# A change to a kernel

A Trainium2 kernel in raw Bass. Each change is traced through the code before it is run; then its result is given, and at the end why.

## The inputs

From the reference program:

~~~python
kernel_name = 'mk_gnn_resnorm_d4_gnn_r8_589de8'
~~~

The reference program's inputs, by name, type and shape:

~~~text
x: float32 [6250, 128]
src: int32 [206250]
dst: int32 [206250]
edge_weight: float32 [206250]
edge_weight1: float32 [206250, 1]
L0_gnn_query_kernel: float32 [128, 128]
L0_gnn_query_bias: float32 [128]
L0_gnn_key_kernel: float32 [128, 128]
L0_gnn_key_bias: float32 [128]
L0_gnn_kernel: float32 [128, 128]
L0_gnn_bias: float32 [128]
L1_gnn_theta_w: float32 [128, 128]
L1_gnn_phi_w: float32 [128, 128]
L1_gnn_fc1_w: float32 [128, 128]
L1_gnn_bn0_g: float32 [128]
L1_gnn_bn0_b: float32 [128]
L1_gnn_bn1_g: float32 [128]
L1_gnn_bn1_b: float32 [128]
L2_gnn_W: float32 [128, 128]
L2_gnn_b: float32 [128]
L2_gnn_gamma: float32 [128]
L2_gnn_beta: float32 [128]
L3_gnn_W1: float32 [128, 128]
L3_gnn_b1: float32 [128]
L3_gnn_W2: float32 [128, 128]
L3_gnn_b2: float32 [128]
~~~

## The kernel

This version passes the check below. Parts that the changes do not touch are left out, as marked.

~~~python
from contextlib import ExitStack
import concourse.bass as bass
from concourse import mybir
F32 = mybir.dt.float32
BF16 = mybir.dt.bfloat16
I32 = mybir.dt.int32
U32 = mybir.dt.uint32
ALU = mybir.AluOpType
ACT = mybir.ActivationFunctionType
AX = mybir.AxisListType.X
P = 128
D = 128
H = 8
# ... lines 14 to 16 left out
U = 4
EPS = 1e-5
FAR = 1.0e6
class Shapes:
    def __init__(self, nodes, edges):
        self.N, self.E = nodes, edges
        self.NB = -(-nodes // P)
        self.NB1 = (self.NB + 2) // 2 * 2
        self.PAD = self.NB * P
        self.ZROW = self.NB1 * P - 1
        self.SPARE = self.NB
class Sorted:
    def __init__(self, s, loops):
        self.T = -(-s.E // P)
        self.LT = s.NB if loops else 0
# ... lines 32 to 34 left out
        ng = (s.E + self.LT * P) // GE + s.NB
        self.NGS = -(-ng // U) * U
        self.GMIN = (s.E + self.LT * P) // GE // U * U
# ... lines 38 to 40 left out
        self.eng, self.sem, self.n = eng, sem, 0
# ... lines 42 to 56 left out
            def _(pool):
                for s in taken:
                    pool.sem_clear(s)
# ... lines 60 to 62 left out
    def sb(name, cols, dt=F32, parts=P):
        return ctx.enter_context(nc.sbuf_tensor(name, [parts, cols], dt))
    def ps(name, cols, dt=F32):
        return ctx.enter_context(nc.psum_tensor(name, [P, cols], dt))
    def sem(name, own=False):
        if own:
            return k["sems"].ctx.enter_context(nc.semaphore(name))
        taken.append(k["sems"].take(name))
        return taken[-1]
# ... lines 72 to 75 left out
        sb, ps, sem = scope(nc, ctx, k)
# ... lines 77 to 83 left out
            def _(pool):
                nc.gpsimd.iota(fi[:, :], pattern=[[1, P]], base=0, channel_multiplier=0).then_inc(iota_done, 1)
                nc.gpsimd.iota(pi[:, :], pattern=[[1, 1]], base=0, channel_multiplier=1).then_inc(iota_done, 1)
                nc.gpsimd.iota(fw[:, :], pattern=[[1, P], [0, 8]], base=0, channel_multiplier=0).then_inc(iota_done, 1)
# ... lines 88 to 102 left out
                c.go(nc.vector.tensor_scalar(k["before"][:, 3 * P:], ff[:, :], col, None, ALU.is_lt))
                c.step(nc.vector.tensor_scalar(k["after"][:, :], ff[:, :], col, None, ALU.is_gt))
# ... lines 105 to 116 left out
def phase_sort_input(nc, s, z, k, a, key_in, other_in, weight_in, tag):
    with ExitStack() as ctx:
        sb, ps, sem = scope(nc, ctx, k)
# ... lines 120 to 133 left out
        cleared, loaded, stored = sem("cleared"), sem("loaded"), sem("stored")
# ... lines 135 to 152 left out
        with nc.Block() as block:
            @block.sync
            def _(sp):
                sp.wait_ge(cleared, 2 if wf is None else 3)
# ... lines 157 to 175 left out
            def _(pool):
                if not z.LT:
                    return
                nc.gpsimd.iota(li[:, :].rearrange("q (c l) -> q c l", l=P), pattern=[[P * P, z.C], [1, P]],
                               base=-z.T * P, channel_multiplier=P).then_inc(loop_iota, 1)
            @block.vector
            def _(dve):
                c = Chain(dve, step)
                nc.vector.memset(ki[:, :], s.PAD).then_inc(cleared, 1)
                nc.vector.memset(oi[:, :], 0).then_inc(cleared, 1)
                if wf is not None:
                    nc.vector.memset(wf[:, :], 0.0).then_inc(cleared, 1)
# ... lines 188 to 258 left out
def phase_histogram(nc, s, z, k, a, tag):
    with ExitStack() as ctx:
        sb, ps, sem = scope(nc, ctx, k)
# ... lines 262 to 268 left out
        with nc.Block() as block:
            @block.vector
            def _(dve):
                for u in range(2):
                    dve.sem_inc(used[u], 1)
                with dve.Fori(1, n + 1) as i:
# ... lines 275 to 283 left out
            def _(pe):
                nc.tensor.matmul(hist[:, :], k["zero"][:, :], k["zero"][:, 0:s.NB1], start=True, stop=False)
                with pe.Fori(1, n + 1) as i:
                    for u in range(2):
                        pe.wait_ge(made[u], i)
                        for j in range(8):
                            last = nc.tensor.matmul(hist[:, :], of_tile(lo1[u], j), of_tile(hi1[u], j), start=False, stop=False)
                        last.then_inc(used[u], 1)
                nc.tensor.matmul(hist[:, :], k["zero"][:, :], k["zero"][:, 0:s.NB1], start=False, stop=True).then_inc(hist_done, 1)
def phase_offsets(nc, s, z, k, a, L, tag):
    with ExitStack() as ctx:
        sb, ps, sem = scope(nc, ctx, k)
# ... lines 296 to 307 left out
        step, sums, gid_done, diag_done, spread = (sem(x) for x in ("off_step", "sums", "gid_done", "diag_done", "spread"))
        with nc.Block() as block:
            @block.gpsimd
            def _(pool):
                nc.gpsimd.iota(gid_i[:, :], pattern=[[P, z.GC]], base=0, channel_multiplier=1).then_inc(gid_done, 1)
            @block.sync
            def _(sp):
                if z.LT:
                    sp.wait_ge(far_set, 1)
                    sp.dma_start(a["rows"][0:z.NGS * GE, :].rearrange("(p m) c -> p (m c)", p=P), far[:, :]).then_inc(far_out, 16)
                    sp.wait_ge(far_out, 16)
            @block.tensor
            def _(pe):
                nc.tensor.matmul(p1[:, 0:NB1], k["ones"][:, :], a["counts"][:, :], start=True, stop=True)
                nc.tensor.matmul(p1[:, NB1:2 * NB1], k["after"][:, :], a["counts"][:, :], start=True, stop=True).then_inc(sums, 1)
                pe.wait_ge(diag_done, 1)
                for dst, at in ((pb, 0), (po, z.GC)):
                    for c in range(z.GC):
                        last = nc.tensor.matmul(dst[:, c * P:(c + 1) * P], k["ones"][:, :],
                                                diag[:, (at + c) * P:(at + c + 1) * P], start=True, stop=True)
                last.then_inc(spread, 1)
            @block.vector
            def _(dve):
# ... lines 331 to 333 left out
                dve.wait_ge(sums, 1)
# ... lines 335 to 341 left out
                c.step(nc.vector.memset(gc[:, s.NB:], 0.0))
                c.step(nc.vector.tensor_tensor_scan(gend[:, :], k["ones"][:, 0:NB1], gc[:, :], 0.0, ALU.mult, ALU.add))
                c.step(nc.vector.tensor_scalar(m[:, 0:1], gend[:, NB1 - 1:NB1], float(U - 1), None, ALU.add))
# ... lines 345 to 353 left out
                c.step(nc.vector.memset(shift[:, s.NB:], float(z.rows)))
                dve.wait_ge(gid_done, 1)
                c.step(nc.vector.tensor_copy(gid[:, :], gid_i[:, :]))
                for q in range(z.GC):
                    c.step(nc.vector.tensor_scalar(m[:, 0:s.NB], gend[:, 0:s.NB], gid[:, q:q + 1], None, ALU.is_le))
                    c.step(nc.vector.tensor_reduce(gb[:, q:q + 1], m[:, 0:s.NB], AX, ALU.add))
# ... lines 360 to 373 left out
                c.step(nc.vector.tensor_copy(L["block"][:, :], pb[0:1, 0:z.NGS]))
def phase_positions(nc, s, z, k, a, tag):
    with ExitStack() as ctx:
        sb, ps, sem = scope(nc, ctx, k)
# ... lines 378 to 393 left out
        S = {n: [sem(f"{n}{h}") for h in lots] for n in ("krow_in", "oh_turned", "oh_copied", "looked", "counted", "summed", "pos_ready", "ranked")}
# ... lines 395 to 398 left out
        def if_needed(eng):
            if z.LT:
                return ExitStack()
            return eng.If(eng.value_load(a["disorder"][0:1, 0:1], min_val=0, max_val=z.rows) > 0)
        with nc.Block() as block:
            @block.sync
            def _(sp):
                with if_needed(sp), sp.Fori(1, n + 2) as i:
                    for h in lots:
                        sp.wait_ge(S["ranked"][h], i)
                        src = a["keyrow"][bass.ds((i - 1) * 16 * P + h * 4 * P, 4 * P)]
                        sp.dma_start(krow[h][:, :], src.rearrange("(o l) -> o l", o=1).broadcast_to([P, 4 * P])).then_inc(S["krow_in"][h], 16)
            @block.vector
            def _(dve):
# ... lines 413 to 427 left out
                def place(i, h):
# ... lines 429 to 434 left out
                    nc.vector.tensor_tensor(sel[v][:, :].rearrange("p (j b) -> p j b", j=4), look[v][:, :].rearrange("p (j b) -> p j b", j=4),
                                            hi1[h // 2][:, :].rearrange("p (b t) -> p t b", t=8)[:, v * 4:v * 4 + 4, :], ALU.mult
                                            ).then_inc(S["summed"][h], 1)
                    dve.wait_ge(S["summed"][h], i * 3 - 2)
                    nc.vector.tensor_reduce(base[v][:, :], sel[v][:, :].rearrange("p (j b) -> p j b", j=4), AX, ALU.add
                                            ).then_inc(S["summed"][h], 1)
                    dve.wait_ge(S["summed"][h], i * 3 - 1)
                    dve.wait_ge(S["ranked"][h], i + 1)
                    nc.vector.tensor_tensor(base[v][:, :], base[v][:, :], rank[h][:, :], ALU.add).then_inc(S["summed"][h], 1)
                    dve.wait_ge(S["summed"][h], i * 3)
# ... lines 445 to 447 left out
                with if_needed(dve):
# ... lines 449 to 455 left out
                    with dve.Fori(1, n + 1) as i:
# ... lines 457 to 461 left out
            def _(pool):
                with if_needed(pool):
# ... lines 464 to 467 left out
                    with pool.Fori(1, n + 1) as i:
# ... lines 469 to 478 left out
            def _(pe):
                with if_needed(pe), pe.Fori(1, n + 1) as i:
# ... lines 481 to 497 left out
            def _(act):
                with if_needed(act), act.Fori(1, n + 1) as i:
                    for h in lots:
                        act.wait_ge(S["oh_turned"][h], i)
                        nc.scalar.copy(lo1T[h % 2][:, :], tp[h % 2][:, :]).then_inc(S["oh_copied"][h], 1)
def rounds_of(eng, L, z):
    return eng.value_load(L["rounds"][0:1, 0:1], min_val=1, max_val=z.NGS // U)
def phase_lists(nc, s, z, k, a, L, tag):
    with ExitStack() as ctx:
        sb, ps, sem = scope(nc, ctx, k)
# ... lines 508 to 513 left out
        with nc.Block() as block:
            def load_groups(eng, mine, landed):
                n = rounds_of(eng, L, z)
                with eng.Fori(0, n) as i:
                    first = [eng.value_load(a["gfirst"][0:1, bass.ds(i * U + u, 1)], min_val=0, max_val=z.rows) for u in mine]
                    for u, f in zip(mine, first):
                        eng.dma_start(raw[:, bass.ds((i * U + u) * 16, 16)],
# ... lines 521 to 524 left out
            def _(sp):
                sp.wait_ge(raw_clear, 1)
                if z.LT:
                    sp.dma_start(raw[:, :].rearrange("p (g x) -> p g x", x=4 * G),
                                 a["rows"][0:z.NGS * GE, :].rearrange("(g p j) c -> p g (j c)", p=P, j=G)).then_inc(raw_in, 16)
                    sp.wait_ge(raw_in, 16)
                    sp.sem_inc(raw_clear, 2)
                else:
                    load_groups(sp, range(0, U // 2), raw_in)
            @block.scalar
            def _(act):
                if not z.LT:
                    act.wait_ge(raw_clear, 1)
                    load_groups(act, range(U // 2, U), raw_in2)
# ... lines 539 to 561 left out
        def sb(name, cols, dt=F32, parts=P):
            return ctx.enter_context(nc.sbuf_tensor(name + tag, [parts, cols], dt))
# ... lines 564 to 578 left out
        sb, ps, sem = scope(nc, ctx, k)
# ... lines 580 to 582 left out
            def _(sp):
                for dst, src in loads:
                    sp.dma_start(dst, src).then_inc(loaded, 16)
                sp.wait_ge(loaded, 16 * len(loads))
def phase_dense(nc, s, k, src, weights, bias, outs, tag, blocks_out=True):
    F = weights.shape[1]
    with ExitStack() as ctx:
        sb, ps, sem = scope(nc, ctx, k)
# ... lines 591 to 594 left out
        S = {n: [sem(f"d_{n}{u}") for u in range(2)] for n in ("copied", "turned", "xT_ready", "product", "evacuated")}
        n = s.NB1 // 2
        with nc.Block() as block:
            @block.vector
            def _(dve):
# ... lines 600 to 602 left out
                with dve.Fori(1, n + 1) as i:
                    for u in range(2):
                        dve.wait_ge(S["turned"][u], i)
                        nc.vector.tensor_copy(xb[u][:, :], src[:, bass.ds(((i - 1) * 2 + u) * D, D)]).then_inc(S["copied"][u], 1)
# ... lines 607 to 611 left out
            def _(pe):
                with pe.Fori(1, n + 1) as i:
                    for u in range(2):
                        pe.wait_ge(S["copied"][u], i)
# ... lines 616 to 624 left out
            def _(act):
                for u in range(2):
                    act.sem_inc(S["evacuated"][u], 1)
                with act.Fori(1, n + 1) as i:
                    for u in range(2):
                        act.wait_ge(S["product"][u], i + 1)
                        for c0, c1, func, dest in outs:
                            last = nc.scalar.activation(dest((i - 1) * 2 + u), ops[u][:, c0:c1], func)
                        last.then_inc(S["evacuated"][u], 1)
def phase_split(nc, s, k, src, parts, tag):
    with ExitStack() as ctx:
        sb, ps, sem = scope(nc, ctx, k)
# ... lines 637 to 639 left out
            def _(dve):
                c = Chain(dve, step)
                for n, part in enumerate(parts):
                    c.step(nc.vector.tensor_copy(part[:, :], src[:, :]))
                    if n < 2:
                        c.step(nc.vector.tensor_tensor(src[:, :], src[:, :], part[:, :], ALU.subtract))
# ... lines 646 to 649 left out
        sb, ps, sem = scope(nc, ctx, k)
# ... lines 651 to 653 left out
            def _(sp):
                for table, tile, F in pairs:
                    store_table(sp, table, tile, F, stored)
                sp.wait_ge(stored, 16 * len(pairs))
def over_blocks(row, s):
    return row.unsqueeze(1).broadcast_to([P, s.NB1, row.shape[1]])
def blocks(t, f=D):
    return t[:, :].rearrange("p (b f) -> p b f", f=f)
def phase_layernorm(nc, s, k, y, tag):
    with ExitStack() as ctx:
        sb, ps, sem = scope(nc, ctx, k)
        sq, m, sd, rs = sb("ln_sq" + tag, s.NB1 * D), sb("ln_m" + tag, s.NB1), sb("ln_sd" + tag, s.NB1), sb("ln_rs" + tag, s.NB1)
        step, centred, squared, var_ready, sd_ready = sem("ln_step"), sem("ln_centred"), sem("ln_squared"), sem("ln_var"), sem("ln_sd")
        with nc.Block() as block:
            @block.vector
            def _(dve):
                c = Chain(dve, step)
                c.step(nc.vector.tensor_reduce(m[:, :], blocks(y), AX, ALU.add))
                c.step(nc.vector.tensor_scalar(m[:, :], m[:, :], 1.0 / D, None, ALU.mult))
                nc.vector.tensor_tensor(blocks(y), blocks(y), m[:, :].unsqueeze(2).broadcast_to([P, s.NB1, D]),
                                        ALU.subtract).then_inc(centred, 1)
                dve.wait_ge(squared, 1)
                c.step(nc.vector.tensor_reduce(m[:, :], blocks(sq), AX, ALU.add))
# ... lines 677 to 679 left out
                c.step(nc.vector.tensor_tensor(blocks(k["x"]), blocks(y), rs[:, :].unsqueeze(2).broadcast_to([P, s.NB1, D]), ALU.mult))
                c.step(nc.vector.memset(k["x"][:, s.NB * D:], 0.0))
            @block.scalar
            def _(act):
                act.wait_ge(centred, 1)
                nc.scalar.activation(sq[:, :], y[:, :], ACT.Square).then_inc(squared, 1)
                act.wait_ge(var_ready, 1)
                nc.scalar.activation(sd[:, :], m[:, :], ACT.Sqrt).then_inc(sd_ready, 1)
def phase_scores(nc, s, z, k, L, Q, att, table, v_dram, att_dram):
    with ExitStack() as ctx:
        sb, ps, sem = scope(nc, ctx, k)
        R = range(U)
# ... lines 692 to 700 left out
        S = {n: [sem(f"s_{n}{u}") for u in R] for n in
             ("idx_set", "oh_made", "oh_turned", "oh_copied", "q_ready", "prod_made", "att_made", "v_copied", "v_free", "stored")}
        go, cleared, zeroed = sem("s_go"), sem("s_cleared"), sem("s_zeroed")
        with nc.Block() as block:
            @block.gpsimd
            def _(pool):
                n = rounds_of(pool, L, z)
                with pool.Fori(1, n + 1) as i:
                    for u in R:
# ... lines 710 to 712 left out
                        nc.gpsimd.tensor_copy(idx[u][:, :], L["gather"][:, bass.ds(((i - 1) * U + u) * G, G)]).then_inc(S["idx_set"][u], 1)
# ... lines 714 to 719 left out
            def _(dve):
                nc.vector.memset(att[:, :], 0.0).then_inc(cleared, 1)
                dve.wait_ge(cleared, 1)
                n = rounds_of(dve, L, z)
# ... lines 724 to 728 left out
                with dve.Fori(1, n + 1) as i:
                    for u in R:
                        g = (i - 1) * U + u
# ... lines 732 to 735 left out
                        last.then_inc(S["oh_made"][u], 1)
                    for u in R:
                        g = (i - 1) * U + u
# ... lines 739 to 750 left out
            def _(pe):
                n = rounds_of(pe, L, z)
                with pe.Fori(1, n + 1) as i:
                    for u in R:
                        pe.wait_ge(S["oh_made"][u], i)
# ... lines 756 to 760 left out
                    for u in R:
                        b = pe.value_load(L["block"][0:1, bass.ds((i - 1) * U + u, 1)], min_val=0, max_val=s.NB)
# ... lines 763 to 770 left out
            def _(act):
                n = rounds_of(act, L, z)
                for u in R:
                    act.sem_inc(S["v_copied"][u], 1)
                with act.Fori(1, n + 1) as i:
                    for u in R:
                        act.wait_ge(S["oh_turned"][u], i + 1)
                        nc.scalar.copy(ohT[u][:, :], tps[u % 2][:, :]).then_inc(S["oh_copied"][u], 1)
                    for u in R:
                        act.wait_ge(landed[u], i * 16 * G)
                        act.wait_ge(S["v_free"][u], i)
                        nc.scalar.copy(vs[u][:, :].rearrange("p (j c) -> p j c", j=G),
                                       kv[u][:, :].rearrange("p (j c) -> p j c", j=G)[:, :, D:]).then_inc(S["v_copied"][u], 1)
            @block.sync
            def _(sp):
                sp.wait_ge(cleared, 1)
# ... lines 787 to 789 left out
                n = rounds_of(sp, L, z)
                for u in R:
                    sp.sem_inc(S["v_free"][u], 1)
                with sp.Fori(1, n + 1) as i:
                    for u in R:
                        g = (i - 1) * U + u
# ... lines 796 to 805 left out
        sb, ps, sem = scope(nc, ctx, k)
# ... lines 807 to 878 left out
            def _(pe):
                pe.wait_ge(pe1, 1)
                for d in range(2):
                    nc.tensor.transpose(tp[0:H, d * P:(d + 1) * P], ends[:, d * H:(d + 1) * H], k["ident"][:, :])
                    last = nc.tensor.transpose(tp[0:H, (2 + d) * P:(3 + d) * P], whole[:, d * H:(d + 1) * H], k["ident"][:, :])
                last.then_inc(pe2, 1)
                for d in range(2):
                    pe.wait_ge(pe1, 2 + d)
                    nc.tensor.transpose(tp[:, 0:H], carT[0:H, 0:P] if d == 0 else carT[0:H, 2:P + 2],
                                        k["ident"][0:H, 0:H]).then_inc(pe2, 1)
            @block.scalar
            def _(act):
                for h in range(H):
                    act.wait_ge(row_done, h + 1)
                    nc.scalar.activation(a3[:, :, h], a3[:, :, h], ACT.Exp).then_inc(out_, 1)
def phase_messages(nc, s, z, k, L, ex, acc, v_dram):
    M = D + H
    with ExitStack() as ctx:
        sb, ps, sem = scope(nc, ctx, k)
        R = range(U)
        vin = [sb(f"m_v{u}", G * D) for u in R]
# ... lines 900 to 907 stand in the diff
                n = rounds_of(sp, L, z)
                with sp.Fori(1, n + 1) as i:
                    for u in R:
                        sp.wait_ge(S["msg_made"][u], i)
                        sp.dma_start(vin[u][:, :], v_dram[bass.ds(((i - 1) * U + u) * P, P), :]).then_inc(S["v_in"][u], 16)
            @block.vector
            def _(dve):
                nc.vector.memset(acc[:, :], 0.0).then_inc(cleared, 1)
                dve.wait_ge(cleared, 1)
                nc.vector.memset(acc[:, :].rearrange("p (b c) -> p b c", c=M)[:, s.NB:, D:], 1.0).then_inc(chain, 1)
                n = rounds_of(dve, L, z)
                for u in R:
                    dve.sem_inc(S["msg_made"][u], 1)
                    dve.sem_inc(S["summed"][u], 1)
                with dve.Fori(1, n + 1) as i:
                    for u in R:
                        g = (i - 1) * U + u
                        dve.wait_ge(S["summed"][u], i)
                        for j in range(G):
                            last = nc.vector.tensor_scalar(oh[u][:, j * P:(j + 1) * P], k["iota_f"][:, :],
                                                           L["place"][:, bass.ds(g * G + j, 1)], None, ALU.is_equal)
                        last.then_inc(S["oh_made"][u], 1)
                        dve.wait_ge(S["v_in"][u], i * 16)
                        nc.vector.tensor_tensor(
                            msg[u][:, :].rearrange("p (j c) -> p j c", j=G)[:, :, 0:D].rearrange("p j (h d) -> p j h d", h=H),
# ... lines 933 to 943 stand in the diff
                n = rounds_of(act, L, z)
                with act.Fori(1, n + 1) as i:
                    for u in R:
                        act.wait_ge(S["summed"][u], i)
# ... lines 948 to 958 stand in the diff
                            last = nc.tensor.matmul(sps[u][:, :], oh[u][:, j * P:(j + 1) * P], msg[u][:, j * M:(j + 1) * M],
                                                    start=(j == 0), stop=(j == G - 1))
                        last.then_inc(S["summed"][u], 1)
def phase_attention_out(nc, s, k, acc, bias):
    M = D + H
    with ExitStack() as ctx:
        sb, ps, sem = scope(nc, ctx, k)
        den, y = sb("den", s.NB1 * H), sb("y0", s.NB1 * D)
        step = sem("ao_step")
        a3 = acc[:, :].rearrange("p (b c) -> p b c", c=M)
        with nc.Block() as block:
            @block.vector
            def _(dve):
                c = Chain(dve, step)
                c.step(nc.vector.reciprocal(den[:, :].rearrange("p (b h) -> p b h", h=H), a3[:, :, D:]))
                for h in range(H):
                    c.go(nc.vector.tensor_tensor(blocks(y)[:, :, h * HD:(h + 1) * HD], a3[:, :, h * HD:(h + 1) * HD],
                                                 den[:, :].rearrange("p (b h) -> p b h", h=H)[:, :, h:h + 1].broadcast_to([P, s.NB1, HD]),
                                                 ALU.mult))
                dve.wait_ge(step, c.n)
                c.step(nc.vector.tensor_tensor(blocks(y), blocks(y), over_blocks(bias[:, :], s), ALU.add))
                c.step(nc.vector.tensor_tensor(y[:, :], y[:, :], k["x"][:, :], ALU.add))
        phase_layernorm(nc, s, k, y, "0")
def phase_gather_sum(nc, s, z, k, L, table, acc, weighted, tag):
    with ExitStack() as ctx:
        sb, ps, sem = scope(nc, ctx, k)
        R = range(U)
# ... lines 986 to 988 left out
        sps = [ps(f"g_ps{u}" + tag, D) for u in R]
        landed = [sem(f"row_landed{u}" + tag, own=True) for u in R]
        S = {n: [sem(f"g_{n}{u}") for u in R] for n in ("idx_set", "oh_made", "summed", "added")}
        cleared, chain, go = sem("g_cleared"), sem("g_chain"), sem("g_go")
        with nc.Block() as block:
            @block.gpsimd
            def _(pool):
                n = rounds_of(pool, L, z)
                with pool.Fori(1, n + 1) as i:
                    for u in R:
                        pool.wait_ge(S["summed"][u], i)
                        pool.sem_inc(go, 1)
                        nc.gpsimd.tensor_copy(idx[u][:, :], L["gather"][:, bass.ds(((i - 1) * U + u) * G, G)]).then_inc(S["idx_set"][u], 1)
# ... lines 1002 to 1007 left out
            def _(dve):
                nc.vector.memset(acc[:, :], 0.0).then_inc(chain, 1)
                n = rounds_of(dve, L, z)
                for u in R:
                    dve.sem_inc(S["summed"][u], 1)
                with dve.Fori(1, n + 1) as i:
                    for u in R:
                        g = (i - 1) * U + u
                        dve.wait_ge(S["summed"][u], i)
# ... lines 1017 to 1023 left out
                        last.then_inc(S["oh_made"][u], 1)
                    for u in R:
                        b = dve.value_load(L["block"][0:1, bass.ds((i - 1) * U + u, 1)], min_val=0, max_val=s.NB)
                        dve.wait_ge(S["summed"][u], i + 1)
                        dve.wait_ge(chain, (i - 1) * U + u + 1)
                        nc.vector.tensor_tensor(acc[:, bass.ds(b * D, D)], acc[:, bass.ds(b * D, D)], sps[u][:, :], ALU.add
                                                ).then_inc(chain, 1)
            @block.tensor
            def _(pe):
                n = rounds_of(pe, L, z)
                with pe.Fori(1, n + 1) as i:
                    for u in R:
                        pe.wait_ge(S["oh_made"][u], i)
                        pe.wait_ge(landed[u], i * 16 * G)
                        for j in range(G):
                            last = nc.tensor.matmul(sps[u][:, :], oh[u][:, j * P:(j + 1) * P], row[u][:, j * D:(j + 1) * D],
                                                    start=(j == 0), stop=(j == G - 1))
                        last.then_inc(S["summed"][u], 1)
def phase_edge_sums(nc, s, z, k, L, Pn, table, e_dram, stats):
    with ExitStack() as ctx:
        sb, ps, sem = scope(nc, ctx, k)
        R = range(U)
# ... lines 1046 to 1053 left out
        S = {n: [sem(f"e_{n}{u}") for u in R] for n in
             ("idx_set", "oh_made", "oh_turned", "oh_copied", "e_made", "e_copied", "e_free", "stored", "stat")}
        go, cleared = sem("e_go"), sem("e_cleared")
        with nc.Block() as block:
            @block.gpsimd
            def _(pool):
                n = rounds_of(pool, L, z)
                with pool.Fori(1, n + 1) as i:
                    for u in R:
                        pool.wait_ge(S["e_made"][u], i)
                        pool.sem_inc(go, 1)
                        nc.gpsimd.tensor_copy(idx[u][:, :], L["gather"][:, bass.ds(((i - 1) * U + u) * G, G)]).then_inc(S["idx_set"][u], 1)
# ... lines 1066 to 1071 left out
            def _(dve):
                nc.vector.memset(stats[:, :], 0.0).then_inc(cleared, 1)
                dve.wait_ge(cleared, 1)
                n = rounds_of(dve, L, z)
# ... lines 1076 to 1078 left out
                with dve.Fori(1, n + 1) as i:
                    for u in R:
                        g = (i - 1) * U + u
# ... lines 1082 to 1085 left out
                        last.then_inc(S["oh_made"][u], 1)
                    for u in R:
                        dve.wait_ge(S["e_copied"][u], i)
                        nc.vector.bn_stats(stats[:, bass.ds(((i - 1) * U + u) * 6, 6)], es[u][:, :]).then_inc(S["stat"][u], 1)
            @block.tensor
            def _(pe):
                n = rounds_of(pe, L, z)
                for u in R:
                    pe.sem_inc(S["e_made"][u], 1)
                with pe.Fori(1, n + 1) as i:
                    for u in R:
                        pe.wait_ge(S["oh_made"][u], i)
# ... lines 1098 to 1102 left out
                    for u in R:
                        b = pe.value_load(L["block"][0:1, bass.ds((i - 1) * U + u, 1)], min_val=0, max_val=s.NB)
# ... lines 1105 to 1115 left out
            def _(act):
                n = rounds_of(act, L, z)
                for u in R:
                    act.sem_inc(S["e_free"][u], 1)
                with act.Fori(1, n + 1) as i:
                    for u in R:
                        act.wait_ge(S["oh_turned"][u], i + 1)
                        nc.scalar.copy(ohT[u][:, :], tps[u % 2][:, :]).then_inc(S["oh_copied"][u], 1)
                    for u in R:
# ... lines 1125 to 1127 left out
                        nc.scalar.copy(es[u][:, :], eps[u][:, :]).then_inc(S["e_copied"][u], 1)
            @block.sync
            def _(sp):
                n = rounds_of(sp, L, z)
                with sp.Fori(1, n + 1) as i:
                    for u in R:
                        sp.wait_ge(S["e_copied"][u], i)
                        sp.dma_start(e_dram[bass.ds(((i - 1) * U + u) * P, P), :], es[u][:, :]).then_inc(S["stored"][u], 16)
                    for u in R:
                        sp.wait_ge(S["stored"][u], i * 16)
                        sp.sem_inc(S["e_free"][u], 1)
def phase_stats(nc, s, z, k, L, stats, g, b, pad_col, sc, sh, tag):
    with ExitStack() as ctx:
        sb, ps, sem = scope(nc, ctx, k)
# ... lines 1142 to 1175 left out
            def _(act):
                act.wait_ge(ready, 1)
                nc.scalar.activation(sd[:, :], v[:, :], ACT.Sqrt).then_inc(sd_ready, 1)
def phase_fc_stats(nc, s, z, k, L, fcT, sc, sh, e_dram, stats, empty):
    with ExitStack() as ctx:
        sb, ps, sem = scope(nc, ctx, k)
        R = range(U)
# ... lines 1183 to 1187 left out
        S = {n: [sem(f"f_{n}{u}") for u in R] for n in ("e_in", "a_made", "z_made", "stat")}
        cleared, r0_made, empty_made, empty_out = sem("f_cleared"), sem("f_r0_made"), sem("f_empty_made"), sem("f_empty_out")
        with nc.Block() as block:
            @block.sync
            def _(sp):
                n = rounds_of(sp, L, z)
                for u in R:
                    sp.sem_inc(S["a_made"][u], 1)
                with sp.Fori(1, n + 1) as i:
                    for u in R:
                        sp.wait_ge(S["a_made"][u], i)
                        sp.dma_start(ein[u][:, :], e_dram[bass.ds(((i - 1) * U + u) * P, P), :]).then_inc(S["e_in"][u], 16)
            @block.scalar
            def _(act):
                nc.scalar.activation(r0[:, :], sh, ACT.Relu).then_inc(r0_made, 1)
                n = rounds_of(act, L, z)
                for u in R:
                    act.sem_inc(S["z_made"][u], 1)
                with act.Fori(1, n + 1) as i:
                    for u in R:
                        act.wait_ge(S["e_in"][u], i * 16)
                        act.wait_ge(S["z_made"][u], i)
                        nc.scalar.activation(act_t[u][:, :], ein[u][:, :], ACT.Relu, bias=sh, scale=sc).then_inc(S["a_made"][u], 1)
            @block.tensor
            def _(pe):
                pe.wait_ge(r0_made, 1)
                nc.tensor.matmul(eps_[:, :], fcT[:, :], r0[:, :], start=True, stop=True).then_inc(empty_made, 1)
                n = rounds_of(pe, L, z)
                with pe.Fori(1, n + 1) as i:
                    for u in R:
                        pe.wait_ge(S["a_made"][u], i + 1)
                        pe.wait_ge(S["stat"][u], i)
                        nc.tensor.matmul(zps[u][:, :], fcT[:, :], act_t[u][:, :], start=True, stop=True).then_inc(S["z_made"][u], 1)
            @block.vector
            def _(dve):
                nc.vector.memset(stats[:, :], 0.0).then_inc(cleared, 1)
                dve.wait_ge(cleared, 1)
                dve.wait_ge(empty_made, 1)
                nc.vector.tensor_copy(empty[:, :], eps_[:, :]).then_inc(empty_out, 1)
                n = rounds_of(dve, L, z)
                for u in R:
                    dve.sem_inc(S["stat"][u], 1)
                with dve.Fori(1, n + 1) as i:
                    for u in R:
                        dve.wait_ge(S["z_made"][u], i + 1)
                        nc.vector.bn_stats(stats[:, bass.ds(((i - 1) * U + u) * 6, 6)], zps[u][:, :]).then_inc(S["stat"][u], 1)
def phase_fc_weights(nc, s, k, fc, sc, sh, fcs, shrow):
    with ExitStack() as ctx:
        sb, ps, sem = scope(nc, ctx, k)
# ... lines 1237 to 1241 left out
            def _(dve):
                c = Chain(dve, step)
                nc.vector.tensor_scalar(t[:, :], fc[:, :], sc, None, ALU.mult).then_inc(made, 1)
                nc.vector.tensor_scalar(dg[:, :], k["ident"][:, :], sh, None, ALU.mult).then_inc(made, 1)
                dve.wait_ge(done, 2)
                c.go(nc.vector.tensor_copy(fcs[:, :], p1[:, :]))
                for j in range(G):
                    c.go(nc.vector.tensor_copy(shrow[:, j * D:(j + 1) * D], p2[:, :]))
                dve.wait_ge(step, c.n)
            @block.tensor
            def _(pe):
                pe.wait_ge(made, 2)
                nc.tensor.transpose(p1[:, :], t[:, :], k["ident"][:, :]).then_inc(done, 1)
                nc.tensor.matmul(p2[:, :], k["ones"][:, :], dg[:, :], start=True, stop=True).then_inc(done, 1)
def phase_edge_out(nc, s, z, k, L, fcs, shrow, sc, sh, e_dram, acc):
    with ExitStack() as ctx:
        sb, ps, sem = scope(nc, ctx, k)
        R = range(U)
        ein = [sb(f"o_e{u}", GE) for u in R]
        act_t = [sb(f"o_a{u}", GE) for u in R]
        zs = [sb(f"o_z{u}", G * D) for u in R]
        zr = [sb(f"o_r{u}", G * D) for u in R]
# ... lines 1264 to 1271 stand in the diff
                n = rounds_of(sp, L, z)
                for u in R:
                    sp.sem_inc(S["a_made"][u], 1)
                with sp.Fori(1, n + 1) as i:
                    for u in R:
                        sp.wait_ge(S["a_made"][u], i)
                        sp.dma_start(ein[u][:, :], e_dram[bass.ds(((i - 1) * U + u) * P, P), :]).then_inc(S["e_in"][u], 16)
            @block.scalar
            def _(act):
                n = rounds_of(act, L, z)
                for u in R:
                    act.sem_inc(S["z_made"][u], 1)
                with act.Fori(1, n + 1) as i:
                    for u in R:
                        act.wait_ge(S["e_in"][u], i * 16)
                        act.wait_ge(S["z_made"][u], i)
                        nc.scalar.activation(act_t[u][:, :], ein[u][:, :], ACT.Relu, bias=sh, scale=sc).then_inc(S["a_made"][u], 1)
                    for u in R:
# ... lines 1290 to 1295 stand in the diff
                with pe.Fori(1, n + 1) as i:
                    for u in R:
                        pe.wait_ge(S["a_made"][u], i + 1)
                        pe.wait_ge(S["z_shifted"][u], i)
                        for j in range(G):
                            last = nc.tensor.matmul(zps[u][:, j * D:(j + 1) * D], act_t[u][:, j * P:(j + 1) * P], fcs[:, :],
# ... lines 1302 to 1307 stand in the diff
                            last = nc.tensor.matmul(sps[u][:, :], oh[u][:, j * P:(j + 1) * P], zr[u][:, j * D:(j + 1) * D],
                                                    start=(j == 0), stop=(j == G - 1))
                        last.then_inc(S["summed"][u], 1)
            @block.vector
            def _(dve):
                nc.vector.memset(acc[:, :], 0.0).then_inc(chain, 1)
                n = rounds_of(dve, L, z)
                for u in R:
                    dve.sem_inc(S["summed"][u], 1)
                    dve.sem_inc(S["z_shifted"][u], 1)
                    dve.sem_inc(S["z_relu"][u], 1)
                with dve.Fori(1, n + 1) as i:
                    for u in R:
                        g = (i - 1) * U + u
                        dve.wait_ge(S["summed"][u], i)
                        for j in range(G):
                            last = nc.vector.tensor_scalar(oh[u][:, j * P:(j + 1) * P], k["iota_f"][:, :],
                                                           L["place"][:, bass.ds(g * G + j, 1)], None, ALU.is_equal)
                        last.then_inc(S["oh_made"][u], 1)
                    for u in R:
# ... lines 1328 to 1338 stand in the diff
        sb, ps, sem = scope(nc, ctx, k)
        rc = sb("em_rc", s.NB1)
        step = sem("em_step")
        with nc.Block() as block:
            @block.vector
            def _(dve):
                c = Chain(dve, step)
                c.step(nc.vector.tensor_scalar(rc[:, :], counts[:, :], 1.0, None, ALU.max))
                c.step(nc.vector.reciprocal(rc[:, :], rc[:, :]))
                c.step(nc.vector.tensor_tensor(blocks(acc), blocks(acc), rc[:, :].unsqueeze(2).broadcast_to([P, s.NB1, D]), ALU.mult))
                c.step(nc.vector.tensor_tensor(acc[:, :], acc[:, :], k["x"][:, :], ALU.add))
                c.step(nc.vector.scalar_tensor_tensor(out=acc[:, :], in0=acc[:, :], scalar=0.0, in1=k["x"][:, :],
                                                      op0=ALU.max, op1=ALU.add))
        phase_layernorm(nc, s, k, acc, "1")
def phase_degrees(nc, s, k, counts, dinv, h):
    with ExitStack() as ctx:
        sb, ps, sem = scope(nc, ctx, k)
        dg, sq = sb("dg_d", s.NB1), sb("dg_s", s.NB1)
        step, ready, rooted = sem("dg_step"), sem("dg_ready"), sem("dg_rooted")
        with nc.Block() as block:
            @block.vector
            def _(dve):
                c = Chain(dve, step)
                nc.vector.tensor_scalar(dg[:, :], counts[:, :], 1.0, None, ALU.add).then_inc(ready, 1)
                dve.wait_ge(rooted, 1)
                c.step(nc.vector.reciprocal(dinv[:, :], sq[:, :]))
                c.step(nc.vector.tensor_tensor(blocks(h), blocks(h), dinv[:, :].unsqueeze(2).broadcast_to([P, s.NB1, D]), ALU.mult))
            @block.scalar
            def _(act):
                act.wait_ge(ready, 1)
                nc.scalar.activation(sq[:, :], dg[:, :], ACT.Sqrt).then_inc(rooted, 1)
def phase_conv_out(nc, s, k, acc, h, dinv, bias, gamma, beta):
    with ExitStack() as ctx:
        sb, ps, sem = scope(nc, ctx, k)
# ... lines 1373 to 1377 left out
        with nc.Block() as block:
            @block.gpsimd
            def _(pool):
                nc.gpsimd.iota(mask_i[:, :], pattern=[[P, s.NB1]], base=0, channel_multiplier=1).then_inc(node_id, 1)
            @block.tensor
            def _(pe):
                for n in range(2):
                    pe.wait_ge(ready, n + 1)
                    nc.tensor.matmul(tot[n][:, :], k["ones"][:, :], part[:, :], start=True, stop=True).then_inc(totals, 1)
            @block.scalar
            def _(act):
                act.wait_ge(ready2, 1)
                nc.scalar.activation(sd[:, :], row[:, :], ACT.Sqrt).then_inc(rooted, 1)
            @block.vector
            def _(dve):
# ... lines 1393 to 1396 left out
                c.step(nc.vector.tensor_tensor(blocks(acc), blocks(acc), dinv[:, :].unsqueeze(2).broadcast_to([P, s.NB1, D]), ALU.mult))
                c.step(nc.vector.tensor_tensor(blocks(acc), blocks(acc), over_blocks(bias[:, :], s), ALU.add))
# ... lines 1399 to 1402 left out
                c.step(nc.vector.scalar_tensor_tensor(out=blocks(acc), in0=blocks(acc), scalar=0.0, in1=m3, op0=ALU.max, op1=ALU.mult))
# ... lines 1404 to 1407 left out
                c.step(nc.vector.tensor_tensor(blocks(acc), blocks(acc), over_blocks(row[:, :], s), ALU.subtract))
                c.step(nc.vector.tensor_tensor(blocks(acc), blocks(acc), m3, ALU.mult))
# ... lines 1410 to 1418 left out
                c.step(nc.vector.tensor_tensor(blocks(acc), blocks(acc), over_blocks(row[:, :], s), ALU.mult))
                c.step(nc.vector.tensor_tensor(blocks(acc), blocks(acc), over_blocks(beta[:, :], s), ALU.add))
                c.step(nc.vector.tensor_tensor(acc[:, :], acc[:, :], k["x"][:, :], ALU.add))
        phase_layernorm(nc, s, k, acc, "2")
def phase_add_x(nc, s, k, y):
    with ExitStack() as ctx:
        sb, ps, sem = scope(nc, ctx, k)
        added = sem("x_added")
        with nc.Block() as block:
            @block.vector
            def _(dve):
                nc.vector.tensor_tensor(y[:, :], y[:, :], k["x"][:, :], ALU.add).then_inc(added, 1)
                dve.wait_ge(added, 1)
def phase_turn(nc, k, pairs, tag):
    with ExitStack() as ctx:
        sb, ps, sem = scope(nc, ctx, k)
# ... lines 1435 to 1450 left out
            def _(pe):
                pe.wait_ge(made, len(pairs))
                for n in range(len(pairs)):
                    last = nc.tensor.transpose(tp[:, n * P:(n + 1) * P], diff[n][:, :], k["ident"][:, :])
                last.then_inc(turned, 1)
def gnn_kernel(nc, x, src, dst, edge_weight, q_w, q_b, k_w, k_b, v_w, att_bias, theta, phi, fc1, g0, b0, g1, b1,
# ... lines 1457 to 1466 left out
    with ExitStack() as top:
# ... lines 1468 to 1507 left out
        L = dict(rounds=tile(top, "rounds_d", 1, I32), block=tile(top, "block_d", zd.NGS, I32, 1),
                 counts=tile(top, "counts_d", s.NB1), place=tile(top, "place_d", zd.NGS * G),
                 gather=tile(top, "gather_d", zd.NGS * G, U32), weight=tile(top, "weight_d", zd.NGS * G))
        sort_edges(nc, s, zd, k, L, dst, src, edge_weight, "_d")
        acc = tile(top, "acc", NF)
# ... lines 1513 to 1535 left out
        with ExitStack() as c0:
# ... lines 1537 to 1539 left out
            phase_load(nc, k, [(w[:, :], conv_w)] + [(t[:, :], spread(v)) for t, v in zip(rows3, (conv_b, gamma, beta))], "w2")
# ... lines 1541 to 1559 left out
        sb, ps, sem = scope(nc, ctx, k)
# ... lines 1561 to 1563 left out
            def _(dve):
                nc.vector.memset(ap, 0.0).then_inc(done, 1)
                dve.wait_ge(done, 1)
def phase_result(nc, s, k, out):
    with ExitStack() as ctx:
        sb, ps, sem = scope(nc, ctx, k)
# ... lines 1570 to 1601 left out
~~~

## The check

Each version is built for the chip and then run in the instruction-level simulator with its race detector on. The run must end, and the outputs must be finite and agree with the reference within bounds. A version can fail by a data race, a semaphore race, a deadlock, NaN or inf, wrong values, a read of memory that it has not written, or a refusal by the build. The simulator fills memory that was never written with NaN and refuses most reads of bytes that still belong to an earlier tile. The race detector takes semaphore waits and drains, with what follows from them, as order. Queue order serves between TensorE's matmuls and transposes, except in the row-tile case below; on another engine it does not order a compute instruction's write after an earlier compute instruction's read, whatever the distance. It also counts as data races, when nothing orders them, two engines on one PSUM bank and 32-partition quadrant, reads included; two matmuls from different row tiles of one tiling mode into one bank and quadrant; and two Pool instructions in which different Q7 cores both read or both write the same 16 partitions, the cores being counted from each operand's start partition. A wait on an engine's compute instruction covers its earlier compute instructions. Most reads of SBUF or PSUM bytes last written under another tensor's name are refused, padding included.

## Change 1, to the kernel above

~~~diff
--- before.py
+++ after.py
@@ -900,8 +900,9 @@
         oh = [sb(f"m_oh{u}", G * P) for u in R]
         msg = [sb(f"msg{u}", G * M) for u in R]
         sps = [ps(f"m_ps{u}", M) for u in R]
-        S = {n: [sem(f"m_{n}{u}") for u in R] for n in ("v_in", "oh_made", "msg_made", "ex_made", "summed", "added")}
-        cleared, chain = sem("m_cleared"), sem("m_chain")
+        sums = [sb(f"m_sum{u}", M) for u in R]
+        S = {n: [sem(f"m_{n}{u}") for u in R] for n in ("v_in", "oh_made", "msg_made", "ex_made", "summed", "copied")}
+        cleared, chain, add_go = sem("m_cleared"), sem("m_chain"), sem("m_add_go")
         with nc.Block() as block:
             @block.sync
             def _(sp):
@@ -933,11 +934,19 @@
                             vin[u][:, :].rearrange("p (j h d) -> p j h d", j=G, h=H),
                             ex[:, bass.ds(g * G * H, G * H)].rearrange("p (j h) -> p j h", j=G).unsqueeze(3).broadcast_to([P, G, H, HD]),
                             ALU.mult).then_inc(S["msg_made"][u], 1)
-                    for u in R:
-                        b = dve.value_load(L["block"][0:1, bass.ds((i - 1) * U + u, 1)], min_val=0, max_val=s.NB)
-                        dve.wait_ge(S["summed"][u], i + 1)
-                        dve.wait_ge(chain, (i - 1) * U + u + 1)
-                        nc.vector.tensor_tensor(acc[:, bass.ds(b * M, M)], acc[:, bass.ds(b * M, M)], sps[u][:, :], ALU.add
+            @block.gpsimd
+            def _(pool):
+                n = rounds_of(pool, L, z)
+                pool.sem_inc(chain, U)
+                for u in R:
+                    pool.sem_inc(S["copied"][u], 1)
+                with pool.Fori(1, n + 1) as i:
+                    blocks = [pool.value_load(L["block"][0:1, bass.ds((i - 1) * U + u, 1)], min_val=0, max_val=s.NB) for u in R]
+                    for u, b in zip(R, blocks):
+                        pool.wait_ge(S["copied"][u], i + 1)
+                        pool.wait_ge(chain, i * U + u + 1)
+                        pool.sem_inc(add_go, 1)
+                        nc.gpsimd.tensor_tensor(acc[:, bass.ds(b * M, M)], acc[:, bass.ds(b * M, M)], sums[u][:, :], ALU.add
                                                 ).then_inc(chain, 1)
             @block.scalar
             def _(act):
@@ -948,11 +957,16 @@
                         nc.scalar.copy(msg[u][:, :].rearrange("p (j c) -> p j c", j=G)[:, :, D:],
                                        ex[:, bass.ds(((i - 1) * U + u) * G * H, G * H)].rearrange("p (j h) -> p j h", j=G)
                                        ).then_inc(S["ex_made"][u], 1)
+                    for u in R:
+                        act.wait_ge(S["summed"][u], i + 1)
+                        act.wait_ge(chain, (i - 1) * U + u + 2)
+                        nc.scalar.copy(sums[u][:, :], sps[u][:, :]).then_inc(S["copied"][u], 1)
             @block.tensor
             def _(pe):
                 n = rounds_of(pe, L, z)
                 with pe.Fori(1, n + 1) as i:
                     for u in R:
+                        pe.wait_ge(S["copied"][u], i)
                         pe.wait_ge(S["msg_made"][u], i + 1)
                         pe.wait_ge(S["ex_made"][u], i)
                         for j in range(G):
@@ -1264,8 +1278,9 @@
         oh = [sb(f"o_oh{u}", G * P) for u in R]
         zps = [ps(f"o_zps{u}", G * D) for u in R]
         sps = [ps(f"o_sps{u}", D) for u in R]
-        S = {n: [sem(f"o_{n}{u}") for u in R] for n in ("e_in", "a_made", "z_made", "z_shifted", "z_relu", "oh_made", "summed")}
-        chain = sem("o_chain")
+        sums = [sb(f"o_sum{u}", D) for u in R]
+        S = {n: [sem(f"o_{n}{u}") for u in R] for n in ("e_in", "a_made", "z_made", "z_shifted", "z_relu", "oh_made", "summed", "copied")}
+        chain, add_go = sem("o_chain"), sem("o_add_go")
         with nc.Block() as block:
             @block.sync
             def _(sp):
@@ -1290,6 +1305,10 @@
                         act.wait_ge(S["z_shifted"][u], i + 1)
                         act.wait_ge(S["summed"][u], i)
                         nc.scalar.activation(zr[u][:, :], zs[u][:, :], ACT.Relu).then_inc(S["z_relu"][u], 1)
+                    for u in R:
+                        act.wait_ge(S["summed"][u], i + 1)
+                        act.wait_ge(chain, (i - 1) * U + u + 2)
+                        nc.scalar.copy(sums[u][:, :], sps[u][:, :]).then_inc(S["copied"][u], 1)
             @block.tensor
             def _(pe):
                 n = rounds_of(pe, L, z)
@@ -1302,6 +1321,7 @@
                                                     start=True, stop=True)
                         last.then_inc(S["z_made"][u], 1)
                     for u in R:
+                        pe.wait_ge(S["copied"][u], i)
                         pe.wait_ge(S["oh_made"][u], i)
                         pe.wait_ge(S["z_relu"][u], i + 1)
                         for j in range(G):
@@ -1328,11 +1348,19 @@
                         dve.wait_ge(S["z_made"][u], i + 1)
                         dve.wait_ge(S["z_relu"][u], i)
                         nc.vector.tensor_tensor(zs[u][:, :], zps[u][:, :], shrow[:, :], ALU.add).then_inc(S["z_shifted"][u], 1)
-                    for u in R:
-                        b = dve.value_load(L["block"][0:1, bass.ds((i - 1) * U + u, 1)], min_val=0, max_val=s.NB)
-                        dve.wait_ge(S["summed"][u], i + 1)
-                        dve.wait_ge(chain, (i - 1) * U + u + 1)
-                        nc.vector.tensor_tensor(acc[:, bass.ds(b * D, D)], acc[:, bass.ds(b * D, D)], sps[u][:, :], ALU.add
+            @block.gpsimd
+            def _(pool):
+                n = rounds_of(pool, L, z)
+                pool.sem_inc(chain, U)
+                for u in R:
+                    pool.sem_inc(S["copied"][u], 1)
+                with pool.Fori(1, n + 1) as i:
+                    blocks = [pool.value_load(L["block"][0:1, bass.ds((i - 1) * U + u, 1)], min_val=0, max_val=s.NB) for u in R]
+                    for u, b in zip(R, blocks):
+                        pool.wait_ge(S["copied"][u], i + 1)
+                        pool.wait_ge(chain, i * U + u + 1)
+                        pool.sem_inc(add_go, 1)
+                        nc.gpsimd.tensor_tensor(acc[:, bass.ds(b * D, D)], acc[:, bass.ds(b * D, D)], sums[u][:, :], ALU.add
                                                 ).then_inc(chain, 1)
 def phase_edge_mean(nc, s, k, acc, counts):
     with ExitStack() as ctx:
~~~

### Trace

1. Hunks, in order.
- Messages setup: adds SBUF `m_sum{u}` ([128, 136] fp32, four of them), replaces semaphores "added" by "copied", and adds `add_go`.
- Messages DVE: the add loop into `acc` goes, and a Pool block with `sem_inc(chain, U)`, primes of "copied" and the adds appears.
- Messages ACT: copies `sps[u]` to `sums[u]`. PE: waits on "copied".
- Edge-out setup: adds `o_sum{u}` ([128, 128]), "copied" and `add_go`. Its ACT, PE and DVE/Pool hunks repeat the pattern, with block width D.

2. Start of `chain` in messages. The increments are the 1.0 memset on DVE (+1), `pool.sem_inc(chain, U)` (+4) and each add (+1). Pool waits for `i * U + u + 1`: 5, 6, 7, 8 at i=1 and 9, 10, 11, 12 at i=2. The first wait, 5, needs both start increments, since no add exists yet. It therefore covers the memset of `acc[:, s.NB:, D:]`, and the zero memset before it through `dve.wait_ge(cleared, 1)`. The wait of 6 needs add (1,0). At i=n, u=3 it asks 4n+4, which is 5 plus the 4n-1 earlier adds. Each Pool read-modify-write of `acc` follows the previous one's completion, as the Trainium skill's GPSIMD engine page asks of dependent Pool instructions that cross cores.

3. Can ACT's `chain` wait be met by different increments? It asks `(i - 1) * U + u + 2`: 2, 3, 4, 5 at i=1. The +1 and the +4 come from two engines, so either could arrive first. Before this wait ACT waits for `S["summed"][u]` ≥ 2. That needs PE's matmuls, and PE waited for `msg_made` ≥ 2 from a DVE instruction after the chain memset, and for `copied` ≥ 1, which Pool raises after its chain increment. Both start increments are therefore ordered before ACT looks, and the value is already at least 5. At i=2, u=0 it asks 6, which only add (1,0) supplies. At i=n, u=3 it asks 4n+1 = 5 + 4(n-1), all adds of trip n-1. The suspicion is answered by `pe.wait_ge(S["copied"][u], i)` together with the `msg_made` wait.

4. Lifetime of `sums[u]`. ACT writes it at trip i and increments `copied[u]` to i+1. Pool waits for `i + 1` before reading: 2 at i=1, from the prime plus ACT's copy. The overwrite at i=2 waits for add (1,u) as step 3 counts, so the write-after-read is held. The first read follows a full 136-column write under the same name, and Pool reads 136 columns.

5. Lifetime of `sps[u]`. PE writes after `copied[u]` ≥ i: the prime at i=1, ACT's copy of trip 1 at i=2, the copy of trip n-1 at the last. ACT reads after `summed[u]` ≥ i+1: 2 at i=1, from DVE's prime and PE's first group. Could ACT reading `sps[0]` meet PE writing `sps[1]` in one bank? The old DVE read of `sps[0]` needed only `summed[0]`, with PE free to enter u=1, so that pairing would already have collided under the check unless the tensors sit in different banks. The change adds no PSUM tensor and replaces DVE by ACT as the reader. GpSimd reads only SBUF `sums`, so the PSUM prohibition on the PSUM page of the Trainium skill is kept.

6. Waits removed with the DVE loop: `summed` ≥ i+1 and the chain wait. DVE's remaining writes to `oh[u]` and `msg[u]` at trip i+1 are preceded by `dve.wait_ge(S["summed"][u], i)` evaluated with the new i, which covers PE's reads. `vin[u]` is reloaded on `msg_made`, untouched. DVE touches `acc` only in its memsets. Nothing else used the removed waits.

7. Deadlock in messages. Pool primes `copied` to 1 before its loop without waiting. At trip 1 ACT makes all four `ex` parts before any sum copy, DVE makes all four messages, PE runs, ACT copies and Pool adds. At trip i ACT's extra copies wait only for PE's same trip and Pool's trip i-1. PE's trip i needs ACT's `ex` parts, which precede those copies, and copies of trip i-1. The last trip leaves nothing waiting for a trip n+1. No cycle forms.

8. "copied" increments: Pool's prime and ACT's copies. ACT's first copy requires `summed` ≥ 2, hence PE past `copied` ≥ 1, hence the prime. PE at i=2 needs 2, only ACT's first copy. Counts are unique. `add_go` has no waiter; it is a plain counter.

9. Pool operands. `value_load` reads `(i - 1) * U + u`, from 0 to 4n-1, with n at most NGS/U. b is at most NB; `acc` has NB1 ≥ NB+1 blocks, so `b * M` plus 136 stays inside. All four loads precede the adds, and `zip` pairs each with its u. Local `blocks` shadows the module helper only inside this function, which never calls it. The fp32 tensor_tensor has all operands in SBUF at partition 0, each Q7 core on its own partitions. DVE's two-input work may hold the shared port, which costs time only.

10. Edge-out. `chain` starts with 1 from the whole `acc` memset and 4 from Pool, so the step 2 and 3 numbers recur. The DVE increment is ordered before ACT's wait through PE's `oh_made` ≥ 1, whose instructions follow the memset. PE's z-product loop comes first, then its sum loop waits for `copied` ≥ i. ACT runs `act_t`, then `zr`, then copies; PE's sum at trip i needs `z_relu`, made before the copies. DVE needs `z_made` and `z_relu`, neither behind trip i's adds. `zr[u]` and `oh[u]` are still guarded by `summed` ≥ i, and `zs[u]` by `z_relu`. No cycle and no unguarded buffer.

11. Phase end. The last Pool adds increment `chain` with no waiter inside the block. The old last DVE adds and dense ACT writes also had none before the next phase read them, so the block end must order engine completion; its treatment of Pool is not printed. Space growth is 2176 and 2048 bytes per partition, with the totals unprinted. Semaphores: 27 and 34, under the 43 that scores takes through `k["sems"].take` in one scope.

12. Forecast: addition order is kept by `chain`, so values should agree. The riskiest new access is ACT's overwrite of `sums[u]` against Pool's earlier read, closed by `act.wait_ge(chain, (i - 1) * U + u + 2)`. No fault was found; leftover risk lies in the unprinted space total and the block end.

Verdict before the run: it passes the check (chance of passing: 86 in 100).

### Result

The version passed the check.

## Why change 1 passed

A near version failed with a data race:

~~~text
RaceCondition: Single-core race (core 0)
WRITE(m_sum0) without proper synchronization with prior op READ(m_sum0) which is Pool instruction #3879, but this WRITE is only synchronized with Pool instructions through #3878.
Prior Instruction I-2909 :  PL TensorTensor out=[dt.float32@acc0_set:R[Pool_tmp_2914][[6800, 128], [1, 136]]] in=[dt.float32@acc0_set:R[Pool_tmp_2914][[6800, 128], [1, 136]], dt.float32@m_sum0_set:[[136, 128], [1, 136]]] op=AluOpType.add  update:S[summed3]++1
[cut]
~~~

From that version to this one (the hunks that bear on the fault; 2 others are left out):

~~~diff
--- before.py
+++ after.py
@@ -938,6 +938,6 @@
             def _(pool):
                 n = rounds_of(pool, L, z)
+                pool.sem_inc(chain, U)
                 for u in R:
-                    pool.sem_inc(S["added"][u], 1)
                     pool.sem_inc(S["copied"][u], 1)
                 with pool.Fori(1, n + 1) as i:
@@ -945,9 +945,8 @@
                     for u, b in zip(R, blocks):
                         pool.wait_ge(S["copied"][u], i + 1)
-                        pool.wait_ge(chain, (i - 1) * U + u + 1)
+                        pool.wait_ge(chain, i * U + u + 1)
                         pool.sem_inc(add_go, 1)
                         nc.gpsimd.tensor_tensor(acc[:, bass.ds(b * M, M)], acc[:, bass.ds(b * M, M)], sums[u][:, :], ALU.add
                                                 ).then_inc(chain, 1)
-                        pool.sem_inc(S["added"][u], 1)
             @block.scalar
             def _(act):
@@ -961,5 +960,5 @@
                     for u in R:
                         act.wait_ge(S["summed"][u], i + 1)
-                        act.wait_ge(S["added"][u], i)
+                        act.wait_ge(chain, (i - 1) * U + u + 2)
                         nc.scalar.copy(sums[u][:, :], sps[u][:, :]).then_inc(S["copied"][u], 1)
             @block.tensor
@@ -1309,5 +1308,5 @@
                     for u in R:
                         act.wait_ge(S["summed"][u], i + 1)
-                        act.wait_ge(S["added"][u], i)
+                        act.wait_ge(chain, (i - 1) * U + u + 2)
                         nc.scalar.copy(sums[u][:, :], sps[u][:, :]).then_inc(S["copied"][u], 1)
             @block.tensor
@@ -1353,6 +1352,6 @@
             def _(pool):
                 n = rounds_of(pool, L, z)
+                pool.sem_inc(chain, U)
                 for u in R:
-                    pool.sem_inc(S["added"][u], 1)
                     pool.sem_inc(S["copied"][u], 1)
                 with pool.Fori(1, n + 1) as i:
@@ -1360,9 +1359,8 @@
                     for u, b in zip(R, blocks):
                         pool.wait_ge(S["copied"][u], i + 1)
-                        pool.wait_ge(chain, (i - 1) * U + u + 1)
+                        pool.wait_ge(chain, i * U + u + 1)
                         pool.sem_inc(add_go, 1)
                         nc.gpsimd.tensor_tensor(acc[:, bass.ds(b * D, D)], acc[:, bass.ds(b * D, D)], sums[u][:, :], ALU.add
                                                 ).then_inc(chain, 1)
-                        pool.sem_inc(S["added"][u], 1)
 def phase_edge_mean(nc, s, k, acc, counts):
     with ExitStack() as ctx:
~~~

The riskiest place is ACT's overwrite of `sums[u]` while Pool may still be reading it. In this version the add carries `.then_inc(chain, 1)`, so the count rises on completion. ACT waits `chain` ≥ `(i - 1) * U + u + 2`. The memset and `pool.sem_inc(chain, U)` give 5 at the start, so trip 1 asks only 2 to 5. Trip 2 asks 6, 7, 8, 9, and 6 needs the completed add of trip 1, u=0. Pool's own waits, 5 to 8 and then 9 to 12, keep the adds serial, so each count names one add.

The near version let ACT wait on `added`, raised by a bare `pool.sem_inc(S["added"][u], 1)` behind the add. The rule is in the Trainium skill's PSUM page: the sequencer waits only for earlier instructions to be dispatched, so a trailing sequencer increment is no completion signal. The message agrees: the prior read of `m_sum0` is the Pool add #3879, while the write is synchronized only through #3878. The writer is likely ACT's `nc.scalar.copy(sums[u][:, :], ...)`, which the message does not name. The same lines in the edge-output phase were changed alike; the message shows only the messages phase.

The trace in hindsight. Steps 2 to 4 decided it: the start value 5, the wait of 6 at trip 2 and the wait of 4n+1 at trip n recount correctly, and the count is raised by the add itself. The trace did not contrast this with a bare `sem_inc` after the add, which is the failure of the near version. Step 5 leaned on the passing code for bank placement, and step 11 on the unprinted space total and block end. The pass settles these doubts for the simulator's check; behaviour on the chip is not run.

To carry over. When a reader moves to another engine and its buffer is reused, check that the writer's wait counts an increment that proves the read complete, such as one attached to the reading instruction, not a sequencer `sem_inc` issued behind it with no covering wait or drain between. Recount the start value so that the wait cannot be met before that read completes.
